# Attention score matmuls split into 64-row halves that skip masked corners, with deferred GpSimd rotary steps and a retuned filler schedule

A Trainium2 kernel in Tile, reviewed for correctness before it was run.

## The reference

~~~python
import numpy as np
import jax
import jax.numpy as jnp
def _softmax(x, axis=-1):
    return jax.nn.softmax(x, axis=axis)
def _gelu(x):
    return jax.nn.gelu(x, approximate=True)
def _silu(x):
    return jax.nn.silu(x)
def _sigmoid(x):
    return jax.nn.sigmoid(x)
def _layernorm(x, axis=-1, eps=1e-05):
    m = jnp.mean(x, axis=axis, keepdims=True)
    v = jnp.var(x, axis=axis, keepdims=True)
    return (x - m) / jnp.sqrt(v + eps)
def _scatter_add(tgt, idx, src, axis=0):
    return tgt.at[idx].add(src)
def _segment_sum(src, seg, n):
    return jax.ops.segment_sum(src, seg, n)
kernel_name = 'mk_seq_preln_d1_jaxref_r8_db6601'
def setup_inputs(seed: int=0):
    np.random.seed(seed)
    _w = jnp.asarray
    def _L0_attn_setup():
        import math
        import jax, jax.numpy as jnp
        import numpy as np
        D_MODEL = 512
        N_HEADS = 32
        N_KV_HEADS = 8
        D_HEAD = D_MODEL // N_HEADS
        GROUP = N_HEADS // N_KV_HEADS
        ROPE = dict(rope_theta=500000.0, factor=32.0, hi_freq_factor=4.0, lo_freq_factor=1.0, original_context_length=1024)
        def _rope_cos_sin(head_dim, pos, dtype):
            idx = jnp.arange(0, head_dim, 2, dtype=jnp.float32) / head_dim
            freq = 1.0 / (2.0 * math.pi) * ROPE['rope_theta'] ** (-idx)
            factor, lo, hi = (ROPE['factor'], ROPE['lo_freq_factor'], ROPE['hi_freq_factor'])
            L0 = ROPE['original_context_length']
            freq_low, freq_high = (lo / L0, hi / L0)
            freq_scaled = jnp.where(freq < freq_low, freq / factor, freq)
            smooth = jnp.clip((L0 * freq - lo) / (hi - lo), 0.0, 1.0)
            freq_smooth = (1.0 - smooth) * (freq / factor) + smooth * freq
            is_mid = (freq >= freq_low) & (freq <= freq_high)
            freq = jnp.where(is_mid, freq_smooth, freq_scaled)
            phase = 2.0 * math.pi * pos.astype(jnp.float32)[:, None] * freq[None, :]
            emb = jnp.concatenate([phase, phase], axis=-1)
            return (jnp.cos(emb).astype(dtype), jnp.sin(emb).astype(dtype))
        def _rotate_half(x):
            h = x.shape[-1] // 2
            return jnp.concatenate([-x[..., h:], x[..., :h]], axis=-1)
        key = jax.random.key(seed)
        ks = jax.random.split(key, 5)
        B, T = (1, 256)
        s = 0.02
        return {'resid': jax.random.normal(ks[0], (B, T, D_MODEL), jnp.float32), 'Wq': jax.random.normal(ks[1], (D_MODEL, D_MODEL), jnp.float32) * s, 'Wk': jax.random.normal(ks[2], (D_MODEL, N_KV_HEADS * D_HEAD), jnp.float32) * s, 'Wv': jax.random.normal(ks[3], (D_MODEL, N_KV_HEADS * D_HEAD), jnp.float32) * s, 'Wo': jax.random.normal(ks[4], (D_MODEL, D_MODEL), jnp.float32) * s}
    _L0_attn_in = _L0_attn_setup()
    def _L0_ffn_setup():
        import jax, jax.numpy as jnp
        import numpy as np
        D = 512
        F = 1376
        B, S = (4, 256)
        key = jax.random.key(seed)
        k_x, k_g, k_u, k_d = jax.random.split(key, 4)
        scale = 0.02
        return {'x': jax.random.normal(k_x, (B, S, D), dtype=jnp.float32), 'W_gate': jax.random.normal(k_g, (F, D), dtype=jnp.float32) * scale, 'W_up': jax.random.normal(k_u, (F, D), dtype=jnp.float32) * scale, 'W_down': jax.random.normal(k_d, (D, F), dtype=jnp.float32) * scale}
    _L0_ffn_in = _L0_ffn_setup()
    _d = {'L0_attn_resid': _L0_attn_in['resid'], 'L0_attn_Wq': _L0_attn_in['Wq'], 'L0_attn_Wk': _L0_attn_in['Wk'], 'L0_attn_Wv': _L0_attn_in['Wv'], 'L0_attn_Wo': _L0_attn_in['Wo'], 'L0_ffn_W_gate': _L0_ffn_in['W_gate'], 'L0_ffn_W_up': _L0_ffn_in['W_up'], 'L0_ffn_W_down': _L0_ffn_in['W_down']}
    _x0 = _d['L0_attn_resid']
    _d['L0_attn_resid'] = jax.random.normal(jax.random.fold_in(jax.random.key(seed), 1), (4, 512, 512), dtype=_x0.dtype)
    del _x0
    return _d
def reference(L0_attn_resid, L0_attn_Wq, L0_attn_Wk, L0_attn_Wv, L0_attn_Wo, L0_ffn_W_gate, L0_ffn_W_up, L0_ffn_W_down):
    def _L0_attn_ref(resid, Wq, Wk, Wv, Wo):
        import math
        import jax, jax.numpy as jnp
        import numpy as np
        D_MODEL = 512
        N_HEADS = 32
        N_KV_HEADS = 8
        D_HEAD = D_MODEL // N_HEADS
        GROUP = N_HEADS // N_KV_HEADS
        ROPE = dict(rope_theta=500000.0, factor=32.0, hi_freq_factor=4.0, lo_freq_factor=1.0, original_context_length=1024)
        def _rope_cos_sin(head_dim, pos, dtype):
            idx = jnp.arange(0, head_dim, 2, dtype=jnp.float32) / head_dim
            freq = 1.0 / (2.0 * math.pi) * ROPE['rope_theta'] ** (-idx)
            factor, lo, hi = (ROPE['factor'], ROPE['lo_freq_factor'], ROPE['hi_freq_factor'])
            L0 = ROPE['original_context_length']
            freq_low, freq_high = (lo / L0, hi / L0)
            freq_scaled = jnp.where(freq < freq_low, freq / factor, freq)
            smooth = jnp.clip((L0 * freq - lo) / (hi - lo), 0.0, 1.0)
            freq_smooth = (1.0 - smooth) * (freq / factor) + smooth * freq
            is_mid = (freq >= freq_low) & (freq <= freq_high)
            freq = jnp.where(is_mid, freq_smooth, freq_scaled)
            phase = 2.0 * math.pi * pos.astype(jnp.float32)[:, None] * freq[None, :]
            emb = jnp.concatenate([phase, phase], axis=-1)
            return (jnp.cos(emb).astype(dtype), jnp.sin(emb).astype(dtype))
        def _rotate_half(x):
            h = x.shape[-1] // 2
            return jnp.concatenate([-x[..., h:], x[..., :h]], axis=-1)
        B, T, _ = resid.shape
        q = (resid @ Wq).reshape(B, T, N_HEADS, D_HEAD).transpose(0, 2, 1, 3)
        k = (resid @ Wk).reshape(B, T, N_KV_HEADS, D_HEAD).transpose(0, 2, 1, 3)
        v = (resid @ Wv).reshape(B, T, N_KV_HEADS, D_HEAD).transpose(0, 2, 1, 3)
        cos, sin = _rope_cos_sin(D_HEAD, jnp.arange(T), resid.dtype)
        cos = cos[None, None]
        sin = sin[None, None]
        q = q * cos + _rotate_half(q) * sin
        k = k * cos + _rotate_half(k) * sin
        qg = q.reshape(B, N_KV_HEADS, GROUP, T, D_HEAD)
        att = jnp.einsum('bhgqd,bhkd->bhgqk', qg.astype(jnp.float32), k.astype(jnp.float32)) / math.sqrt(D_HEAD)
        causal = jnp.tril(jnp.ones((T, T), dtype=bool))
        att = jnp.where(causal[None, None, None], att, -jnp.inf)
        probs = jax.nn.softmax(att, axis=-1).astype(resid.dtype)
        ctx = jnp.einsum('bhgqk,bhkd->bhgqd', probs, v)
        out = ctx.reshape(B, N_HEADS, T, D_HEAD).transpose(0, 2, 1, 3).reshape(B, T, D_MODEL)
        return out @ Wo
    def _L0_ffn_ref(x, W_gate, W_up, W_down):
        import jax, jax.numpy as jnp
        import numpy as np
        D = 512
        F = 1376
        B, S = (4, 256)
        out_shape = x.shape[:-1] + (W_down.shape[0],)
        xt = x.reshape(-1, x.shape[-1])
        up = xt @ W_up.T
        gate = jax.nn.silu(xt @ W_gate.T)
        y = gate * up @ W_down.T
        return y.reshape(out_shape)
    x = L0_attn_resid
    x = x + _L0_attn_ref(_layernorm(x, axis=-1), L0_attn_Wq, L0_attn_Wk, L0_attn_Wv, L0_attn_Wo)
    x = x + _L0_ffn_ref(_layernorm(x, axis=-1), L0_ffn_W_gate, L0_ffn_W_up, L0_ffn_W_down)
    return x
_drawn_inputs = setup_inputs
def setup_inputs(seed=0):
    import zlib
    import numpy as np
    out = dict(_drawn_inputs(seed))
    spreads = {}
    factors = {'L0_attn_Wq': 8.0, 'L0_attn_Wk': 8.0}
    for name, (base, spread) in spreads.items():
        noise = np.random.default_rng([zlib.crc32(name.encode()), seed]).standard_normal(out[name].shape)
        drawn = base * np.exp(spread * noise) if base else spread * noise
        out[name] = jnp.asarray(drawn.astype(out[name].dtype))
    for name, factor in factors.items():
        out[name] = (out[name] * factor).astype(out[name].dtype)
    return out
~~~

## The kernel before

This version passed the check below.

~~~python
import math
from collections import deque
from contextlib import ExitStack
import numpy as np
import concourse.bass as bass
import concourse.tile as tile
from concourse import mybir
from concourse.bass import ts
from concourse.masks import make_identity
from concourse._compat import with_exitstack
F32 = mybir.dt.float32
AF = mybir.ActivationFunctionType
ALU = mybir.AluOpType
PSUM = bass.MemoryType.PSUM
B, T, D = 4, 512, 512
NH, NKV, DH = 32, 8, 16
FF = 1376
P = 128
NT = T // P
NK = D // P
NF = (FF + P - 1) // P
EPS = 1e-5
MASKED = -1e30
BIG = 3.0e38
HEAD_ROWS = np.array(
    [
        (4 * (4 * t + r) + 2 * u + hf) * DH + d
        for t in range(2)
        for u in range(2)
        for r in range(4)
        for hf in range(2)
        for d in range(DH)
    ]
)
KEY_ROWS = np.array([(4 * t + r) * DH + d for r in range(4) for t in range(2) for d in range(DH)])
ROTATE = [16 * hf + (d + 8) % 16 for hf in range(2) for d in range(DH)]
SWAP = [(d + 16) % 32 for d in range(32)]
GROUPS = [(b, m, hf) for b in range(B) for m in range(4) for hf in range(2)]
def rope_table():
    f = np.float32
    idx = np.arange(0, DH, 2, dtype=f) / f(DH)
    freq = f(1.0 / (2.0 * math.pi)) * np.power(f(500000.0), -idx)
    factor, lo, hi, length = f(32.0), f(1.0), f(4.0), f(1024.0)
    scaled = np.where(freq < lo / length, freq / factor, freq)
    smooth = np.clip((length * freq - lo) / (hi - lo), f(0.0), f(1.0))
    mixed = (f(1.0) - smooth) * (freq / factor) + smooth * freq
    freq = np.where((freq >= lo / length) & (freq <= hi / length), mixed, scaled).astype(f)
    phase = f(2.0 * math.pi) * np.arange(T, dtype=f)[None, :] * freq[:, None]
    cos, sin = np.cos(phase), np.sin(phase)
    row = np.arange(P)
    d = row % DH
    sign = np.where(d < DH // 2, -1.0, 1.0).astype(f)[:, None]
    first = (row % 32 < DH).astype(f)[:, None]
    ones = [(row % 32 == at).astype(f)[:, None] for at in (16, 0)]
    return np.concatenate([cos[d % 8], sin[d % 8] * sign, first, f(1.0) - first, *ones], axis=1).astype(f)
@with_exitstack
def preln_block_kernel(
    ctx: ExitStack,
    tc: tile.TileContext,
    x: bass.AP,
    wq: bass.AP,
    wk: bass.AP,
    wv: bass.AP,
    wo: bass.AP,
    wg: bass.AP,
    wu: bass.AP,
    wd: bass.AP,
    rope: bass.AP,
    out: bass.AP,
):
    nc = tc.nc
    const = ctx.enter_context(tc.tile_pool(name="const", bufs=1))
    work = ctx.enter_context(tc.tile_pool(name="work", bufs=1))
    small = ctx.enter_context(tc.tile_pool(name="small", bufs=4))
    ps_sc = ctx.enter_context(tc.tile_pool(name="ps_sc", bufs=1, space=PSUM))
    ps_av = ctx.enter_context(tc.tile_pool(name="ps_av", bufs=1, space=PSUM))
    ps_mm = ctx.enter_context(tc.tile_pool(name="ps_mm", bufs=3, space=PSUM))
    dram = ctx.enter_context(tc.tile_pool(name="dram", bufs=1, space=bass.MemoryType.DRAM))
    ctx.enter_context(tc.manual_schedule())
    ident = const.tile([P, P], F32, name="ident")
    make_identity(nc, ident)
    neghalf = const.tile([P, 1], F32, name="neghalf")
    nc.gpsimd.memset(neghalf, -0.5)
    mask = const.tile([P, T], F32, name="mask")
    nc.gpsimd.memset(mask, 0.0)
    nc.gpsimd.affine_select(
        out=mask[:, T - P :],
        in_=mask[:, T - P :],
        compare_op=ALU.is_ge,
        fill=MASKED,
        base=0,
        pattern=[[-1, P]],
        channel_multiplier=1,
    )
    shared = const.tile([P, 3, 2, NK, P], F32, name="shared")
    flat = shared.rearrange("p a b k m -> p (a b k m)")
    wq_sb = flat[:, : NK * D].rearrange("p (k m) -> p k m", k=NK)
    wk_sb, wv_sb = shared[:, 2, 0, :, :], shared[:, 2, 1, :, :]
    wo_sb = const.tile([P, NK, D], F32, name="wo_sb")
    wd_sb = const.tile([P, NF, D], F32, name="wd_sb")
    rope_sb = const.tile([P, 2 * T + 4], F32, name="rope_sb")
    cos, sin = rope_sb[:, 0:T], rope_sb[:, T : 2 * T]
    first, second, one16, one0 = (rope_sb[:, 2 * T + n : 2 * T + n + 1] for n in range(4))
    halves = (first, second)
    low = [const.tile([P, 32], F32, name=f"low{n}") for n in range(3)]
    lowest = [dram.tile([P, 32], F32, name=f"lowest{n}") for n in range(2)]
    homes = [const.tile([P, NF, T], F32, name=f"home{n}") for n in range(3)] + [wd_sb]
    spill = dram.tile([P, NF, T], F32, name="spill")
    def values(n):
        return homes[n][:, 8:11, :].rearrange("p a c -> p (a c)").rearrange("p (j g d) -> p j g d", j=NT, g=NKV)
    cx = [const.tile([P, T], F32, name=f"cx{m}") for m in range(4)]
    e0 = const.tile([P, 4, T], F32, name="e0")
    e1 = const.tile([P, 4, T], F32, name="e1")
    e2 = const.tile([P, 4, 2 * P], F32, name="e2")
    xnTs = [const.tile([P, NK, T], F32, name=f"xnT{n}") for n in range(2)]
    xnT_of = {0: xnTs[0], 1: homes[3][:, :NK, :], 2: xnTs[0], 3: xnTs[1]}
    flip = [dram.tile([D, T], F32, name=f"flip{n}") for n in range(2)]
    pairs = [ps_sc.tile([P, 2, T], F32, name=f"sc{n}") for n in range(2)]
    plain, less = pairs
    av = ps_av.tile([P, T], F32, name="av")
    def load_w(t, src):
        nc.sync.dma_start(out=t, in_=src.rearrange("(k p) m -> p k m", p=P))
    full = deque()
    thin = [True]
    def emptied(n):
        for _ in range(n):
            for _, step in full.popleft():
                step()
    def bank():
        emptied(max(len(full) - 1, 0))
        return ps_mm.tile([P, T], F32, tag="mm", name="mm")
    xr = {}
    def load_xr(b, i):
        t = work.tile([P, D], F32, tag="xr", name="xr", bufs=6)
        nc.sync.dma_start(out=t, in_=x[b, ts(i, P), :])
        xr[b, i] = t
    def statistics(src):
        st = small.tile([P, 6], F32, tag="st", name="st")
        mv = small.tile([P, 2], F32, tag="mv", name="mv")
        rstd = small.tile([P, 1], F32, tag="rstd", name="rstd")
        nc.vector.bn_stats(st, src)
        nc.vector.bn_aggr(mv, st)
        nc.vector.tensor_scalar(rstd, mv[:, 1:2], EPS, None, ALU.add)
        nc.gpsimd.tensor_tensor(rstd, rstd, neghalf, ALU.pow)
        return src, mv, rstd
    def normalised(dst, found, by_act=False):
        src, mv, rstd = found
        if by_act:
            shift = mv[:, 1:2]
            nc.vector.tensor_scalar(shift, mv[:, 0:1], rstd, -1.0, ALU.mult, ALU.mult)
            nc.scalar.activation(dst, src, AF.Identity, bias=shift, scale=rstd)
        else:
            nc.vector.tensor_scalar(dst, src, mv[:, 0:1], rstd, ALU.subtract, ALU.mult)
    aside, later, later_act = deque(), deque(), deque()
    soon = deque()
    def do(queue, n=1):
        for _ in range(min(n, len(queue))):
            queue.popleft()[1]()
    def odd_steps(us, banks=True):
        for n in range(len(soon)):
            left, step = soon.popleft()
            if left > 0:
                soon.append((left - 1, step))
            else:
                aside.appendleft(step)
        while True:
            queue = (unread and later) or aside or (banks and full and full[0]) or later
            if not queue:
                return
            us -= queue[0][0]
            if us < -0.15:
                return
            do(queue)
            if full and not full[0]:
                full.popleft()
    narrow = [False]
    def product_of(out, lhsT, rhs, start, stop):
        if not narrow[0]:
            nc.tensor.matmul(out, lhsT=lhsT, rhs=rhs, start=start, stop=stop)
            return
        for c in range(0, out.shape[0], 32):
            nc.tensor.matmul(out[c : c + 32], lhsT=lhsT[:, c : c + 32], rhs=rhs, start=start, stop=stop)
    def transposed(xn, i, xnT):
        pt = bank()
        for k in range(NK):
            nc.tensor.transpose(pt[:, ts(k, P)], xn[:, ts(k, P)], ident)
        src = pt.rearrange("p (k q) -> p k q", k=NK)
        if i % 2 and not thin[0]:
            nc.vector.tensor_copy(xnT[:, :, ts(i, P)], src)
        else:
            nc.scalar.copy(xnT[:, :, ts(i, P)], src)
    def flipped(xn, i, n, dst, last=NT - 1):
        t = work.tile([P, D], F32, tag="g", name="xt", bufs=2)
        nc.vector.transpose(t, xn)
        turned = flip[n].rearrange("(c d) (i r s) -> i r d c s", d=32, r=4, s=32)
        for r in range(4):
            rows = t[32 * r : 32 * r + 32, :]
            nc.sync.dma_start(out=turned[i, r], in_=rows.rearrange("d (c s) -> d c s", s=32))
        for a in [i - 1, i] if i == last else [i - 1] if i > 0 else []:
            nc.sync.dma_start(out=dst[:, :, ts(a, P)], in_=flip[n].rearrange("(k p) t -> p k t", p=P)[:, :, ts(a, P)])
    def portions(products, finish, n=2):
        made = {}
        def part(a):
            if a == 0:
                made["ps"] = bank()
            for step in products[len(products) * a // n : len(products) * (a + 1) // n]:
                step(made["ps"])
            if a == n - 1:
                full.append(deque(finish(made["ps"])))
                if not thin[0]:
                    emptied(len(full))
        return [lambda a=a: part(a) for a in range(n)]
    def projected(w, m, xnT, finish):
        def product(ps, k, at):
            product_of(ps[:, at], w[:, k, ts(m, P)], xnT[:, k, at], k == 0, k == NK - 1)
        steps = [lambda ps, k=k, h=h: product(ps, k, ts(h, 2 * P)) for h in range(2) for k in range(NK)]
        return [(0.43, step) for step in portions(steps, finish, 8)]
    def rotated(ps, dst, engine=nc.gpsimd):
        rot = work.tile([P, T], F32, tag="rot", name="rot", bufs=4)
        def sines():
            nc.vector.stream_shuffle(rot, ps, ROTATE)
            engine.tensor_tensor(rot, rot, sin, ALU.mult)
        def cosines():
            nc.vector.tensor_tensor(dst, ps, cos, ALU.mult)
            engine.tensor_tensor(dst, dst, rot, ALU.add)
        return [(0.73, sines), (0.69, cosines)]
    def both_steps(measure, norm, flip, tiles=range(NT), norm_us=0.6, flip_us=0.75):
        for i in tiles:
            yield 1.05, lambda i=i: measure(i)
            for a in [i - 1, i] if i == NT - 1 else [i - 1] if i > 0 else []:
                yield norm_us, lambda a=a: norm(a)
                yield flip_us, lambda a=a: flip(a)
    def both_steps_apart(measure, norm, flip, flip_us):
        steps = {"m": (1.05, measure), "n": (0.2, norm), "f": (flip_us, flip)}
        for kind, i in ("m0", "m1", "n0", "m2", "f0", "n1", "m3", "f1", "n2", "n3", "f2", "f3"):
            cost, step = steps[kind]
            yield cost, lambda step=step, i=int(i): step(i)
    def projections(b, n, early=False):
        home, xa, found, xn, ready = homes[n], {}, {}, {}, []
        xnT = xnT_of[b]
        def load(i):
            if early:
                xa[i] = xr[b, i]
            else:
                xa[i] = work.tile([P, D], F32, tag="xa", name="xa", bufs=4)
                nc.sync.dma_start(out=xa[i], in_=x[b, ts(i, P), :])
        def measure(i):
            found[i] = statistics(xa[i])
        def norm(i):
            xn[i] = work.tile([P, D], F32, tag="xa", name="xa", bufs=4) if early else xa[i]
            normalised(xn[i], found[i], by_act=b > 1)
        def flip(i):
            if b % 2:
                flipped(xn[i], i, 1, xnT)
            ready.append(i)
        def keys():
            def finish(ps):
                kr = work.tile([P, T], F32, tag="rot", name="kr", bufs=4)
                def spread():
                    ks = work.tile([P, T], F32, tag="rot", name="ks", bufs=4)
                    nc.vector.stream_shuffle(ks, kr, SWAP)
                    for t, hf, src in ((0, 0, kr), (1, 1, kr), (0, 1, ks), (1, 0, ks)):
                        nc.gpsimd.tensor_scalar(
                            home[:, 4 + 2 * t + hf, :], src, halves[hf], (one16, one0)[hf], ALU.mult, ALU.add
                        )
                last = spread if early else lambda: soon.append((1, (0.75, spread)))
                return [*rotated(ps, kr, nc.vector if early else nc.gpsimd), (0.0, last)]
            return projected(wk_sb, 0, xnT, finish)
        def vals():
            def product(ps, i, k):
                product_of(ps[:, ts(i, P)], xnT[:, k, ts(i, P)], wv_sb[:, k, :], k == 0, k == NK - 1)
            def finish(ps):
                def copy():
                    nc.scalar.copy(
                        values(n)[:, :, :, DH : 2 * DH].rearrange("p i g d -> p (i g) d"),
                        ps.rearrange("p (a d) -> p a d", d=DH),
                    )
                return [(0.0, copy)]
            steps = [lambda ps, i=i, k=k: product(ps, i, k) for i in range(NT) for k in range(NK)]
            return [(0.45, step) for step in portions(steps, finish, 8)]
        def queries(m):
            engine = nc.vector if early and m == 0 else nc.gpsimd
            return projected(wq_sb, m, xnT, lambda ps: rotated(ps, home[:, m, :], engine))
        def begin():
            for i in range(NT):
                load(i)
            if b > 1:
                aside.extend(both_steps_apart(measure, norm, flip, 0.75 if b % 2 else 0.0))
            else:
                aside.extend(both_steps(measure, norm, flip, flip_us=0.75 if b % 2 else 0.0))
        def tail(i):
            while i not in ready:
                do(aside)
            if b % 2 == 0:
                transposed(xn[i], i, xnT)
        turned = [(0.0 if b % 2 else 0.45, lambda i=i: tail(i)) for i in range(NT)]
        rest = [*keys(), *queries(0), *vals()]
        for m in range(1, 4):
            rest += queries(m)
        return (0.0, begin), turned, rest
    def attended(b, by_pe=()):
        found, xn, ready = {}, {}, []
        def measure(i):
            found[i] = statistics(xr[b, i])
        def norm(i):
            xn[i] = work.tile([P, D], F32, tag="xa", name="xn", bufs=4)
            normalised(xn[i], found[i])
        def flip(i):
            if i not in by_pe:
                flipped(xn[i], i, b % 2, xnTs[0], last=NT - 1 - len(by_pe))
            ready.append(i)
        def outp(i):
            def product(ps, m):
                do(later, len(later))
                product_of(ps, cx[m][:, ts(i, P)], wo_sb[:, m, :], m == 0, m == 3)
            def finish(ps):
                def add():
                    nc.vector.tensor_tensor(xr[b, i], ps, xr[b, i], ALU.add)
                    aside.extend(both_steps(measure, norm, flip, [i]))
                return [(0.69, add)]
            return [(1.72, step) for step in portions([lambda ps, m=m: product(ps, m) for m in range(4)], finish)]
        def tail():
            while NT - 1 not in ready:
                do(aside)
            for i in by_pe:
                transposed(xn[i], i, xnTs[0])
        def begin():
            if (b, 0) not in xr:
                for i in range(NT):
                    load_xr(b, i)
        first = [(0.0, begin), *(step for i in range(NT) for step in outp(i))]
        return first, [(0.45 * len(by_pe), tail)]
    wgu = {}
    def load_f(c):
        if c >= B * NF or c in wgu:
            return
        f = c % NF
        n = min(P, FF - f * P)
        t = shared[:, (c + 2) % 3, :, :, :]
        for a, w in enumerate((wg, wu)):
            load_w(t[:, a, :, :n], w[:, f * P : f * P + n])
        wgu[c] = t
    def hidden(b, n):
        gs = {}
        def half(f, a):
            c = b * NF + f
            m = min(P, FF - f * P)
            def product(ps, k):
                if a == 0 and k == 0:
                    load_f(c + 2)
                product_of(ps[:m, :], wgu[c][:, a, k, :m], xnTs[0][:, k, :], k == 0, k == NK - 1)
            def finish(ps):
                return [(0.69, lambda: gated(ps))]
            def gated(ps):
                if a == 0:
                    gs[f] = work.tile([P, T], F32, tag="g", name="g", bufs=2)
                    nc.scalar.activation(gs[f][:m, :], ps[:m, :], AF.Tanh, scale=0.5)
                    nc.vector.scalar_tensor_tensor(gs[f][:m, :], gs[f][:m, :], 1.0, ps[:m, :], ALU.add, ALU.mult)
                else:
                    nc.vector.tensor_tensor(homes[n][:m, f, :], ps[:m, :], gs[f][:m, :], ALU.mult)
            return [(1.72, step) for step in portions([lambda ps, k=k: product(ps, k) for k in range(NK)], finish)]
        return [step for f in range(NF) for a in range(2) for step in half(f, a)]
    def down(b, n, tiles=range(NT)):
        py = {}
        def part(i, lo, hi):
            if lo == 0:
                py[i] = bank()
            for f in range(lo, hi):
                m = min(P, FF - f * P)
                product_of(py[i], homes[n][:m, f, ts(i, P)], wd_sb[:m, f, :], f == 0, f == NF - 1)
            if hi == NF:
                nc.vector.scalar_tensor_tensor(xr[b, i], py[i], 0.5, xr[b, i], ALU.mult, ALU.add)
                nc.sync.dma_start(out=out[b, ts(i, P), :], in_=xr[b, i])
        for i in tiles:
            for lo, hi in ((0, 2), (2, 4), (4, 6), (6, 8), (8, NF)):
                yield 0.858 * (hi - lo), lambda i=i, lo=lo, hi=hi: part(i, lo, hi)
    qa = {}
    def masked(g):
        if g >= len(GROUPS):
            return
        b, m, hf = GROUPS[g]
        qa[g] = work.tile([P, T], F32, tag="qa", name="qa", bufs=3)
        nc.gpsimd.tensor_scalar(qa[g], homes[HOME[b]][:, m, :], halves[hf], 1.0, ALU.mult, ALU.mult)
    def keys_of(g):
        b, m, hf = GROUPS[g]
        return homes[HOME[b]][:, 4 + 2 * (m // 2) + hf, :]
    def rows_of(r):
        return slice(32 * r, 32 * r + 32)
    def plain_score(g, r, i, dst):
        k = keys_of(g)[rows_of(r), : P * (i + 1)]
        nc.tensor.matmul(dst, lhsT=qa[g][rows_of(r), ts(i, P)], rhs=k, start=True, stop=True)
    def less_score(g, r, j, dst):
        k = keys_of(g)[rows_of(r), ts(j, P)]
        nc.tensor.matmul(dst, lhsT=k, rhs=qa[g][rows_of(r), P * j :], start=True, stop=True)
    def both_scores(h, g, visit):
        for c, i, j, heads in visit:
            for r in heads:
                if h < len(GROUPS):
                    plain_score(h, r, i, plain[:, r % 2, c : c + P * (i + 1)])
                else:
                    less_score(g, r, j, plain[:, r % 2, c : c + T - P * j])
            for r in (2, 3) if heads[0] == 0 else (0, 1):
                less_score(g, r, j, less[:, r % 2, c : c + T - P * j])
    def greatest(g, r, i, src):
        n = P * (i + 1)
        junk = work.tile([P, T], F32, tag="junk", name="junk")
        nc.vector.tensor_tensor_reduce(
            out=junk[:, :n],
            in0=src,
            in1=mask[:, T - n :],
            scale=-1.0,
            scalar=BIG,
            op0=ALU.add,
            op1=ALU.min,
            accum_out=low[g % 3][:, NT * r + i : NT * r + i + 1],
        )
    def all_greatest(h, visit):
        if h < len(GROUPS):
            for c, i, j, heads in visit:
                for r in heads:
                    greatest(h, r, i, plain[:, r % 2, c : c + P * (i + 1)])
    def last_visit(h, g):
        for r in range(4):
            less_score(g, r, 2, pairs[r // 2][:, r % 2, : 2 * P])
        for r in range(4):
            if h < len(GROUPS):
                plain_score(h, r, 1, pairs[r // 2][:, r % 2, 2 * P :])
        for n in (0, 1):
            heads = slice(2 * n, 2 * n + 2)
            exponentials(e2[:, heads, :], pairs[n][:, :, : 2 * P])
            causal(e2, 0, heads)
        masked(g + 3)
        if h < len(GROUPS):
            for r in range(4):
                greatest(h, r, 1, pairs[r // 2][:, r % 2, 2 * P :])
    def turned_round(g):
        if g >= len(GROUPS):
            return
        t = small.tile([P, 32], F32, tag="turned", name="turned", bufs=2)
        nc.vector.transpose(t, low[g % 3])
        nc.sync.dma_start(out=lowest[g % 2], in_=t)
    def laid_out(g):
        if g >= len(GROUPS):
            return
        rows = qa[g].rearrange("(r s) (i a q) -> r s i a q", r=4, i=NT, a=4)[:, 16 * (1 - GROUPS[g][2])]
        src = lowest[g % 2].rearrange("(a u r i) q -> u i r a q", a=4, u=2, r=4)[0]
        for i in range(NT):
            nc.sync.dma_start(out=rows[:, i], in_=src[i])
    def exponentials(dst, src):
        nc.scalar.activation(dst, src, AF.Exp, scale=1.0 / math.sqrt(DH))
    def causal(e, c, heads=slice(0, 4)):
        nc.gpsimd.affine_select(
            out=e[:, heads, c : c + P],
            in_=e[:, heads, c : c + P],
            compare_op=ALU.is_ge,
            fill=0.0,
            base=0,
            pattern=[[0, heads.stop - heads.start], [1, P]],
            channel_multiplier=-1,
        )
    us = {}
    unread = []
    def averages(g):
        b, m, hf = GROUPS[g]
        v = values(HOME[b])
        while unread:
            do(later)
        for j, e, c in ((0, e0, 0), (1, e1, 0), (3, e1, 3 * P), (2, e2, 0)):
            n = T - P * j
            for r in range(4):
                nc.tensor.matmul(
                    av[32 * r : 32 * r + 32, P * j :],
                    lhsT=v[:, j, 4 * (m // 2) + r, DH * (1 - hf) : DH * (3 - hf)],
                    rhs=e[:, r, c : c + n],
                    start=j == 0,
                    stop=j == 2,
                )
        def low_half():
            us[m] = work.tile([P, T], F32, tag="us", name="us", bufs=2)
            nc.scalar.mul(cx[m], av, first)
            nc.scalar.mul(us[m], av, second)
        def high_half():
            nc.vector.scalar_tensor_tensor(cx[m], av, second, cx[m], ALU.mult, ALU.add)
        def high_sums():
            unread.clear()
            nc.vector.scalar_tensor_tensor(us[m], av, first, us[m], ALU.mult, ALU.add)
        def inverse():
            turned = work.tile([P, T], F32, tag="inv", name="inv", bufs=2)
            nc.vector.transpose(turned, us[m])
            us[m, "t"] = turned.rearrange("p (c h s) -> p c h s", h=2, s=DH)
            us[m, "r"] = small.tile([P, T // 32, 2], F32, tag="inverse", name="inverse", bufs=2)
            for h in range(2):
                nc.vector.reciprocal(us[m, "r"][:, :, h : h + 1], us[m, "t"][:, :, 1 - h, 0:1])
        def copies():
            nc.vector.tensor_copy(us[m, "t"], us[m, "r"].unsqueeze(3).broadcast_to([P, T // 32, 2, DH]))
        def scaled():
            nc.vector.transpose(us[m], us[m, "t"].rearrange("p c h s -> p (c h s)"))
            nc.gpsimd.tensor_tensor(cx[m], cx[m], us[m], ALU.mult)
        if hf == 0:
            later_act.append((0.0, low_half))
        else:
            unread.append(m)
            later.extend(((0.75, high_half), (0.75, high_sums), (1.1, inverse), (0.5, copies), (0.75, scaled)))
    HOME = {0: 0, 1: 1, 2: 2, 3: 1}
    def load_columns(t, src, lo, hi):
        nc.sync.dma_start(out=t[:, :, lo:hi], in_=src[:, lo:hi].rearrange("(k p) m -> p k m", p=P))
    for i in range(NT):
        load_xr(0, i)
    nc.gpsimd.memset(values(0), 1.0)
    for t in low:
        nc.gpsimd.memset(t, 0.0)
    load_w(wk_sb, wk)
    nc.sync.dma_start(out=rope_sb, in_=rope)
    load_columns(wq_sb, wq, 0, P)
    (begin1, turned1, rest1), (begin2, turned2, rest2), (begin3, turned3, rest3) = (
        projections(b, b) for b in range(1, B)
    )
    begin, turned, start = projections(0, 0, early=True)
    begin[1]()
    do(aside, len(aside))
    begin1[1]()
    load_w(wv_sb, wv)
    load_columns(wq_sb, wq, P, D)
    load_w(wo_sb, wo)
    thin[0] = False
    for cost, step in turned:
        step()
    for cost, step in start[:4]:
        step()
    do(aside, 6)
    for cost, step in start[4:16]:
        step()
    masked(0)
    masked(1)
    do(aside, 3)
    for cost, step in start[16:28]:
        step()
    low_heads, high_heads = (0, 1), (2, 3)
    visits = (
        ((0, 3, 0, low_heads),),
        ((0, 3, 0, high_heads),),
        ((0, 2, 1, low_heads), (3 * P, 0, 3, low_heads)),
        ((0, 2, 1, high_heads), (3 * P, 0, 3, high_heads)),
    )
    def fill(steps, upto, done):
        while steps and done + steps[0][0] / 2 <= upto:
            cost, step = steps.popleft()
            step()
            done += cost
            if not thin[0]:
                do(aside, 2)
        return done
    thin[0] = True
    opening = deque([*start[28:], *turned1, begin2, *rest1[:16]])
    each = sum(cost for cost, _ in opening) / 6
    done = 0.0
    for h in range(2):
        for n, entries in enumerate((((0, 3),), ((0, 2), (3 * P, 0)), ((0, 1),))):
            for c, i in entries:
                for r in range(4):
                    plain_score(h, r, i, pairs[r // 2][:, r % 2, c : c + P * (i + 1)])
            for r in range(4):
                for c, i in entries:
                    greatest(h, r, i, pairs[r // 2][:, r % 2, c : c + P * (i + 1)])
            if n == 2:
                turned_round(h)
            odd_steps((1.5, 1.0, 2.7 - h)[n])
            if h == 0:
                nc.gpsimd.memset(values(n + 1), 1.0)
            done = fill(opening, each * (3 * h + n + 1), done)
        if h == 0:
            laid_out(0)
            masked(2)
    for cost, step in opening:
        step()
    def slot(b, steps):
        steps = deque(steps)
        total = sum(cost for cost, _ in steps)
        done, part = 0.0, 0.0
        groups = range(8 * b, 8 * b + 8)
        thin[0] = b == 0
        narrow[0] = True
        def gap(n):
            nonlocal done, part
            part += total * ((0.2, 0.225, 0.2875, 0.2875)[n] if thin[0] else 0.2) / 8
            done = fill(steps, part, done)
        for g in groups:
            h = g + 2
            laid_out(g + 1)
            for n, visit in enumerate(visits):
                e = (e0, e0, e1, e1)[n]
                if h < len(GROUPS):
                    both_scores(h, g, visit)
                    exponentials(e[:, slice(0, 2) if n % 2 else slice(2, 4), :], less)
                elif n % 2 == 0:
                    both_scores(h, g, visit)
                    exponentials(e[:, 2:4, :], less)
                    exponentials(e[:, 0:2, :], plain)
                if n == 1:
                    causal(e0, 0)
                if n == 3:
                    causal(e1, 0)
                    causal(e1, 3 * P)
                all_greatest(h, visit)
                if n == 2:
                    do(later_act)
                odd_steps((1.3, 0.95, 0.95, 1.05)[n] if thin[0] else 2.3, n < 3)
                gap(n)
            last_visit(h, g)
            turned_round(h)
            averages(g)
            odd_steps(1.4)
            if not thin[0]:
                gap(4)
        thin[0] = narrow[0] = False
        emptied(len(full))
        if b == B - 1:
            do(later, len(later))
        for cost, step in steps:
            step()
    def after(step):
        return 0.0, step
    def woven(before, others, behind):
        return [*others[:4], *before, *others[4:-1], *behind, others[-1]]
    def spilled():
        nc.scalar.dma_start(out=spill, in_=homes[3])
    def load_down():
        whole = FF // P
        load_w(wd_sb[:, :whole, :], wd[: whole * P, :])
        nc.sync.dma_start(out=wd_sb[: FF - whole * P, whole, :], in_=wd[whole * P :, :])
    def restored():
        nc.scalar.dma_start(out=homes[1], in_=spill)
    turns = [step for pair in zip(turned2, *[iter(rest1[-8:])] * 2) for step in pair]
    slot(0, [*rest1[16:-8], *turns, begin3, *rest2, *turned3, *rest3[:-24]])
    before, behind = attended(0, by_pe=(2, 3))
    tiles = list(down(0, 0))
    cut = len(tiles) // 2
    layer = hidden(0, 0)
    slot(
        1,
        [
            before[0],
            *rest3[-24:-12],
            *before[1:],
            after(lambda: load_f(0)),
            *rest3[-12:-1],
            *behind,
            rest3[-1],
            after(lambda: load_f(1)),
            *layer[:4],
            after(spilled),
            *layer[4:20],
            after(load_down),
            *layer[20:],
            *tiles[:cut],
        ],
    )
    before, behind = attended(1)
    tiles, others = list(down(1, 0)), tiles[cut:]
    slot(2, [after(restored), *woven(before, others, behind), *hidden(1, 0), *tiles[:cut]])
    before, behind = attended(2)
    tiles, others = list(down(2, 2)), tiles[cut:]
    cut -= 4
    slot(3, [*woven(before, others, behind), *hidden(2, 2), *tiles[:cut]])
    before, behind = attended(3)
    for cost, step in [*woven(before, tiles[cut:], behind), *hidden(3, 0), *down(3, 0)]:
        step()
        do(aside, 2)
def kernel(**inputs):
    import concourse.bacc as _bacc
    from concourse.bass_utils import run_bass_kernel_spmd as _run
    a = {name: np.asarray(v) for name, v in inputs.items()}
    arrays = {
        "x": a["L0_attn_resid"],
        "wq": a["L0_attn_Wq"][:, HEAD_ROWS],
        "wk": a["L0_attn_Wk"][:, KEY_ROWS],
        "wv": a["L0_attn_Wv"],
        "wo": a["L0_attn_Wo"][HEAD_ROWS, :],
        "wg": a["L0_ffn_W_gate"].T,
        "wu": a["L0_ffn_W_up"].T,
        "wd": a["L0_ffn_W_down"].T,
        "rope": rope_table(),
    }
    nc = _bacc.Bacc("TRN2", target_bir_lowering=False, num_devices=1)
    sent, args = {}, []
    for name, v in arrays.items():
        v = np.ascontiguousarray(v)
        sent[f"in_{name}"] = v
        args.append(nc.dram_tensor(f"in_{name}", v.shape, mybir.dt.from_np(v.dtype), kind="ExternalInput").ap())
    args.append(nc.dram_tensor("out_0", (B, T, D), F32, kind="ExternalOutput").ap())
    with tile.TileContext(nc) as tc:
        preln_block_kernel(tc, *args)
    r = _run(nc, [sent], core_ids=[0])
    return r.results[0]["out_0"]
~~~

## The change

Each score block is computed as two matmuls of 64 output partitions, and one half omits the 64 columns that lie, for its rows, wholly above the causal diagonal and that the mask discards. The mask add and `affine_select` still cover those columns, and full-width blocks are kept where a bank is first filled. GpSimd rotary multiplies and adds that arise during the fourth visit of a group are queued and issued in `last_visit` after the causal selects, so the selects are not delayed. The share of filler work per gap in the later slots is rebalanced to match.

~~~diff
--- before.py
+++ after.py
@@ -214,16 +214,24 @@
         def product(ps, k, at):
             product_of(ps[:, at], w[:, k, ts(m, P)], xnT[:, k, at], k == 0, k == NK - 1)
         steps = [lambda ps, k=k, h=h: product(ps, k, ts(h, 2 * P)) for h in range(2) for k in range(NK)]
         return [(0.43, step) for step in portions(steps, finish, 8)]
+    held = deque()
+    holding = [False]
+    def release():
+        holding[0] = False
+        while held:
+            held.popleft()()
     def rotated(ps, dst, engine=nc.gpsimd):
         rot = work.tile([P, T], F32, tag="rot", name="rot", bufs=4)
+        def put(step):
+            held.append(step) if holding[0] and engine is nc.gpsimd else step()
         def sines():
             nc.vector.stream_shuffle(rot, ps, ROTATE)
-            engine.tensor_tensor(rot, rot, sin, ALU.mult)
+            put(lambda: engine.tensor_tensor(rot, rot, sin, ALU.mult))
         def cosines():
             nc.vector.tensor_tensor(dst, ps, cos, ALU.mult)
-            engine.tensor_tensor(dst, dst, rot, ALU.add)
+            put(lambda: engine.tensor_tensor(dst, dst, rot, ALU.add))
         return [(0.73, sines), (0.69, cosines)]
     def both_steps(measure, norm, flip, tiles=range(NT), norm_us=0.6, flip_us=0.75):
         for i in tiles:
             yield 1.05, lambda i=i: measure(i)
@@ -256,8 +264,9 @@
         def keys():
             def finish(ps):
                 kr = work.tile([P, T], F32, tag="rot", name="kr", bufs=4)
                 def spread():
+                    release()
                     ks = work.tile([P, T], F32, tag="rot", name="ks", bufs=4)
                     nc.vector.stream_shuffle(ks, kr, SWAP)
                     for t, hf, src in ((0, 0, kr), (1, 1, kr), (0, 1, ks), (1, 0, ks)):
                         nc.gpsimd.tensor_scalar(
@@ -386,13 +395,29 @@
         return homes[HOME[b]][:, 4 + 2 * (m // 2) + hf, :]
     def rows_of(r):
         return slice(32 * r, 32 * r + 32)
     def plain_score(g, r, i, dst):
-        k = keys_of(g)[rows_of(r), : P * (i + 1)]
-        nc.tensor.matmul(dst, lhsT=qa[g][rows_of(r), ts(i, P)], rhs=k, start=True, stop=True)
+        n = P * (i + 1)
+        for c in (64, 0):
+            q = P * i + c
+            m = n if c or i == NT - 1 else n - 64
+            nc.tensor.matmul(
+                dst[c : c + 64, :m],
+                lhsT=qa[g][rows_of(r), q : q + 64],
+                rhs=keys_of(g)[rows_of(r), :m],
+                start=True,
+                stop=True,
+            )
     def less_score(g, r, j, dst):
-        k = keys_of(g)[rows_of(r), ts(j, P)]
-        nc.tensor.matmul(dst, lhsT=k, rhs=qa[g][rows_of(r), P * j :], start=True, stop=True)
+        for c in (0, 64):
+            k, at = P * j + c, c if j else 0
+            nc.tensor.matmul(
+                dst[c : c + 64, at:],
+                lhsT=keys_of(g)[rows_of(r), k : k + 64],
+                rhs=qa[g][rows_of(r), P * j + at :],
+                start=True,
+                stop=True,
+            )
     def both_scores(h, g, visit):
         for c, i, j, heads in visit:
             for r in heads:
                 if h < len(GROUPS):
@@ -428,8 +453,9 @@
         for n in (0, 1):
             heads = slice(2 * n, 2 * n + 2)
             exponentials(e2[:, heads, :], pairs[n][:, :, : 2 * P])
             causal(e2, 0, heads)
+        release()
         masked(g + 3)
         if h < len(GROUPS):
             for r in range(4):
                 greatest(h, r, 1, pairs[r // 2][:, r % 2, 2 * P :])
@@ -581,9 +607,9 @@
         thin[0] = b == 0
         narrow[0] = True
         def gap(n):
             nonlocal done, part
-            part += total * ((0.2, 0.225, 0.2875, 0.2875)[n] if thin[0] else 0.2) / 8
+            part += total * ((0.2, 0.225, 0.2875, 0.2875) if thin[0] else (0.19, 0.19, 0.22, 0.22, 0.18))[n] / 8
             done = fill(steps, part, done)
         for g in groups:
             h = g + 2
             laid_out(g + 1)
@@ -603,8 +629,9 @@
                     causal(e1, 3 * P)
                 all_greatest(h, visit)
                 if n == 2:
                     do(later_act)
+                holding[0] = n == 3
                 odd_steps((1.3, 0.95, 0.95, 1.05)[n] if thin[0] else 2.3, n < 3)
                 gap(n)
             last_visit(h, g)
             turned_round(h)
~~~

## The check

The check is the build for the chip, then a run in the instruction-level simulator with its race detector on. The run must end, and the outputs must be finite and agree with the reference within bounds. The ways it can end:

A. it passes
B. a data race: two accesses to the same memory (SBUF, PSUM or DRAM) that nothing orders, a PSUM bank conflict among them
C. a semaphore race: a wait that different increments can meet, or an increment or clear that is not ordered with a wait and can change what the wait sees
D. deadlock or hang: instructions wait on each other for ever, whether the build finds the cycle, the simulator stops, or the run times out
E. NaN or inf turns up in an output or on the way
F. wrong values: finite, but they differ from the reference by more than the check allows
G. a read of memory that was never written or still holds another tile's data, or an access out of bounds
H. the build refuses the kernel: no space, an operand or instruction that the hardware rules do not allow, or a check of the builder such as low-precision accumulation
I. the chip stops the program with an error

## The review, before the run

**Columns no longer written.** This deserves the least trust.

For `i < 3`, `plain_score` leaves rows 0–63, columns n-64..n, untouched, yet `greatest` still reads `[:, :n]`. `mask[:, T - n :]` ends in the causal block. For those rows, block columns 64–127 exceed the row index, so each carries -1e30. Any finite leftover loses the min.

For `j > 0`, `less_score` leaves rows 64–127, columns 0–63, untouched, and `exponentials` reads them. `causal` keeps only column >= partition, so all of them become 0.0. It is applied at `(e1, 0)`, `(e1, 3 * P)` and `(e2, 0)`, which matches j = 1, 3 and 2. `j == 0` stays full.

**Are the leftovers ever NaN?** The opening's first entry is `(0, 3)` for all four r. With `i == NT - 1`, `m` is 512 for both halves, so all four banks of `pairs` are filled on 128 partitions first. The tiles are allocated once, so no other tile's bytes appear. `start=True` clears bits, not data, as the Trainium skill's PSUM page says. The old code already read one block after another had started in the same bank.

**Overflow.** In `last_visit`, the plain banks can hold raw, unshifted scores. Scaled by 1/4 their deviation is about 13, so passing 88 is very unlikely. For the outputs alone, the select would replace an inf there, but it would still be an inf on the way.

**Shapes.** For j = 1, 2, 3, `dst[c : c + 64, at:]` has width 384, 256 or 128 less `at`, equal to `qa[..., P * j + at :]`. `lhsT` is 32×64. In `plain_score`, destination and keys both have width `m`.

**Tile position.** Rows start at 32r and outputs at 0 or 64. The passing version already used 32×128 and 128×32 tiles with fp32, so 32×64 should build.

**PSUM conflicts.** The two halves use different quadrants. Within a visit each bank receives only one row tile. When a bank changes row tile between visits, intervening reads touch the bank, and Tile orders the new write after them.

**Held GpSimd work.** `held` is FIFO, so `rot * sin` precedes `dst + rot`. Consumers:
- `kr` is read in `spread`, which calls `release()` first.
- Query rows of `home` are read by `masked(g + 3)`, which follows `release()` in `last_visit`. No other `masked` call occurs while holding.
- `spilled` reads all of `homes[3]`. It comes four `layer` steps, 6.88 µs, after `rest3[-1]`. Slot 1 totals about 119.5, so the held gap is 119.5/8 × 0.22 = 3.29 µs. Both cannot fall in one window.

Each group ends with a release, so nothing remains at a slot's end. If `engine is nc.gpsimd` were false, the step would simply run at once.

**`rot` slots, 4 buffers.** A projection completes every 8 steps, 3.44 µs. Held windows are about 1.7 µs in slot 0 and 3.29 µs in slot 1. At most one rotation is held beside a waiting `kr`, and `ks` comes after the flush. No fifth tile waits on an unissued instruction.

**Retuned gaps.** `outp` of the previous batch must read `cx[0]` before the second group's `do(later_act)`. The fractions before that point fall from 1.4 to 1.38 of total/8:
- Slot 1: last `outp` needs 17.2 + 0.86 = 18.06; the limit is 20.62.
- Slot 2: 18.90 + 0.86 = 19.76; the limit is 21.94.
- Slot 3: 19.76; the limit is 20.61, the narrowest margin.

All hold. Non-thin fractions sum to 1.0 and index 4 is used only there.

**Other buffers.** `qa` (3 buffers): `masked(g + 3)` still follows the last `less_score(g, ...)`. `xr` (6 buffers): at most two old plus four new, in unchanged order.

Chances: A 0.87, B 0.03, C 0.01, D 0.02, E 0.01, F 0.03, G 0.01, H 0.02, I 0.00.

Forecast: A

## The result

The version passed the check.

## An earlier try

An earlier version of this change read memory that it had not written, or went out of bounds:

~~~text
RuntimeError: Attempt to read data for psum tensor sc0_113 (id: 1) accessed memory that's partially uninitialized
~~~

From that version to this one:

~~~diff
--- before.py
+++ after.py
@@ -399,7 +399,7 @@
         n = P * (i + 1)
         for c in (64, 0):
             q = P * i + c
-            m = n if c else n - 64
+            m = n if c or i == NT - 1 else n - 64
             nc.tensor.matmul(
                 dst[c : c + 64, :m],
                 lhsT=qa[g][rows_of(r), q : q + 64],
@@ -409,11 +409,11 @@
             )
     def less_score(g, r, j, dst):
         for c in (0, 64):
-            k = P * j + c
+            k, at = P * j + c, c if j else 0
             nc.tensor.matmul(
-                dst[c : c + 64, c:],
+                dst[c : c + 64, at:],
                 lhsT=keys_of(g)[rows_of(r), k : k + 64],
-                rhs=qa[g][rows_of(r), k:],
+                rhs=qa[g][rows_of(r), P * j + at :],
                 start=True,
                 stop=True,
             )
~~~

## Which parts matter

Each of these was run through the same check:

- the change without its part at lines 260 to 260 (from `ks = work.tile([P, T], F32, tag="rot", name="ks", bufs=4)`) of the kernel before: passed the check
- the change without its part at lines 390 to 394 (from `k = keys_of(g)[rows_of(r), : P * (i + 1)]`) of the kernel before: passed the check

## Why

**Unwritten columns, decided by the earlier try.** That try used `m = n if c else n - 64` for every `i`. The first score blocks in code order are the opening's `(0, 3)` entries with `n` = 512. Rows 0–63 of each bank then received 448 columns, and the first `greatest` read all 512. The tool refused `psum tensor sc0_113`, which is the left tile of `pairs` and the first one read.

The present line, `m = n if c or i == NT - 1 else n - 64`, writes all 128 partitions by 512 columns of the four banks before any read. Both tiles are allocated once, so every later skipped corner holds an older score. A later `start=True` does not make those bytes unreadable. The kernel before already read `[:, :, : 2 * P]` after `plain_score` had started in the same bank, and it passed.

The `c if j else 0` exemption was added in the same step and was not run alone. By counting, the opening's full blocks already cover the corner that a narrow `j == 0` block would leave.

**Stale values never reach a result.** In `greatest`, a skipped corner has partition 0–63 and block column 64–127, so `mask` adds -1e30 to every element and the minimum ignores it. In `exponentials`, a skipped corner has partition 64–127 and block column 0–63, and `causal` replaces it with `fill=0.0`. The calls cover `(e1, 0)`, `(e1, 3 * P)` and `(e2, 0)`, one for each narrowed `j`. A narrowed block without its `causal` call would have put old scores into `averages` (not run).

**Held GpSimd steps.** `held` is first in, first out, so `rot * sin` stays ahead of `dst + rot`. In `last_visit`, `release()` stands before `masked(g + 3)`, which reads query rows. Without it, `masked` could read rows whose sine term had not been added (not run).

The `release()` inside `spread` was left out in a run that passed. Counting shows why. `spread` enters `soon` with 1, so it needs two `odd_steps` calls before it reaches `aside`. Holding starts just before the `odd_steps` of `n == 3`, which is called with `banks` false. While the hold lasts, the rotary steps of a key projection can therefore run only in the gap after that call. The next `odd_steps` is the `1.4` one, after `last_visit` has released.

**Retuned gaps.** `low_half` of a new batch writes `cx[0]` at the second group's `do(later_act)`. The first half of the previous batch's last `outp`, which is the last step to read `cx[0]`, must be issued earlier. In slot 3 the total is about 119.5, so 1.38/8 of it gives 20.61 against the 18.04 that this half needs. The 19.76 of the review also counts the second half, which reads `cx[2]` and `cx[3]`, so it is stricter than `cx[0]` requires. With five fractions that still sum to 1, first two that summed to less than about 0.21 would have let the overwrite come first (not run).

**Independence.** The run without lines 390 to 394 keeps full-width scores with the queue and the new fractions, and it passed. The deferral and the retuning therefore do not lean on the narrower matmuls.

**Not settled.** No run removes the `release()` in `last_visit`, or separates the `i == NT - 1` and `j` exemptions. For other inputs, the old scores passing through `Exp` may or may not exceed fp32 range. The select keeps them out of the outputs either way, but an inf would still be an inf on the way.

## On a chip

The pass leaves open whether real engine timing keeps every PSUM access apart. The Trainium skill's page "PSUM — Partial Sum Buffer" says that engines overlapping on one bank and quadrant raise an error, as do concurrent matmuls that write there from different row tiles. That the halves use separate quadrants and one row tile per bank within a visit rests on the code, and no chip run or speed gain is shown.

## The review in hindsight

The forecast was right. The deciding step was "The opening's first entry is `(0, 3)` for all four r", with both halves 512 wide. That is the point on which the earlier try failed and this version passes. Matching each skipped corner to `mask` or to a `causal` call closed the value question.

The `kr` closure, "`kr` is read in `spread`, which calls `release()` first", holds as written. The version without that call passed too, because `soon.append((1, (0.75, spread)))` and the position of the `odd_steps` calls already give the order. The review did not count this, so it did not see that the call is redundant.

The remark that passing 88 is "very unlikely" rests on a deviation alone, without a bound on the tails. For the outputs its next sentence, that the select replaces the value, is enough.

## What to carry to other kernels

When a matmul is narrowed to skip a masked corner, list every reader that still spans the old width. Find the first full write of that region before the first read; an earlier try here failed on exactly that. Then check that the mask or select covers the skipped elements in every path. When work is deferred into a queue, find each consumer and count which flush really precedes it, since one flush here is redundant by that count, and a run without it passed.
